# A change to a kernel

A Trainium2 kernel in raw Bass for eight cores. Each change is traced through the code before it is run; then its result is given, and at the end why.

## The inputs

From the reference program:

~~~python
kernel_name = 'mk_audio_tower_d1_tok_aud1d768_r4_ddd79c'
~~~

The reference program's inputs, by name, type and shape, before any split over the cores:

~~~text
x: float32 [8, 120000]
L0_tok_conv_w0: float32 [128, 1, 10]
L0_tok_ln_g0: float32 [128]
L0_tok_ln_b0: float32 [128]
L0_tok_conv_w1: float32 [128, 128, 3]
L0_tok_ln_g1: float32 [128]
L0_tok_ln_b1: float32 [128]
L0_tok_conv_w2: float32 [128, 128, 3]
L0_tok_ln_g2: float32 [128]
L0_tok_ln_b2: float32 [128]
L0_tok_conv_w3: float32 [128, 128, 3]
L0_tok_ln_g3: float32 [128]
L0_tok_ln_b3: float32 [128]
L0_tok_conv_w4: float32 [128, 128, 3]
L0_tok_ln_g4: float32 [128]
L0_tok_ln_b4: float32 [128]
L0_tok_conv_w5: float32 [128, 128, 2]
L0_tok_ln_g5: float32 [128]
L0_tok_ln_b5: float32 [128]
L0_tok_conv_w6: float32 [128, 128, 2]
L0_tok_ln_g6: float32 [128]
L0_tok_ln_b6: float32 [128]
L0_tok_fln_g: float32 [128]
L0_tok_fln_b: float32 [128]
L0_tok_proj_w: float32 [128, 192]
L0_tok_proj_b: float32 [192]
L0_attn_w_qkv: float32 [576, 192]
L0_attn_w_proj: float32 [192, 192]
L0_attn_b_proj: float32 [192]
L0_ffn_gate_weight: float32 [8, 192]
L0_ffn_gate_bias: float32 [8]
L0_ffn_w1: float32 [8, 128, 192]
L0_ffn_w2: float32 [8, 192, 128]
L0_ffn_w3: float32 [8, 128, 192]
L0_ffn_sw1: float32 [128, 192]
L0_ffn_sw2: float32 [192, 128]
L0_ffn_sw3: float32 [128, 192]
~~~

## The kernel

This version passes the check below. Parts that the changes do not touch are left out, as marked.

~~~python
# ... lines 1 to 3 stand in the diff
import concourse.bass as bass
from concourse import mybir
f32 = mybir.dt.float32
f16 = mybir.dt.float16
bf16 = mybir.dt.bfloat16
i32 = mybir.dt.int32
ACT = mybir.ActivationFunctionType
ALU = mybir.AluOpType
AX = mybir.AxisListType
CH = 128
BATCH, POS_ALL = 8, 374
CORES = 8
POS = -(-POS_ALL // CORES)
POS_PAD = POS + 1
SAMPLES = 320
X_ALL = 120000
TAPS = [10, 3, 3, 3, 3, 2, 2]
STEP0 = 4096
LAYER_COLS = [STEP0 >> l for l in range(6)]
STEPS = BATCH * POS_PAD * 64 // STEP0
BN = 6
EPS_SUM = CH * 1e-5
ROOT_CH = math.sqrt(CH)
QUAD, HALF = 4, 2
COLS = 512
XROWS = HALF * TAPS[0] * QUAD
SROWS = 3 * TAPS[0] * QUAD
X_LEN = STEP0 * (STEPS + 2) + 8
FRONT_SIZES = {"mask": XROWS, "chunk_sum": 8, "w0": CH, "w0_rows": QUAD * CH, "take_high": 1}
FRONT_COLS = sum(FRONT_SIZES.values())
FRONT_ENDS = np.cumsum(list(FRONT_SIZES.values())).tolist()
FRONT = {name: slice(end - size, end) for (name, size), end in zip(FRONT_SIZES.items(), FRONT_ENDS)}
MAGIC = float(0x5F1FFFF9)
NEWTON1 = (-0.703952253, 0.703952253 * 2.38924456)
NEWTON2 = (-0.5 * (1 + 3.2e-7), 1.5 * (1 + 3.2e-7))
G0, G1, G2, G3 = range(4)
FIRST = {G0: 1, G1: 1, G2: 1, G3: 2}
LAST = {G0: STEPS, G1: STEPS, G2: STEPS, G3: STEPS + 3}
UNITS = [("L0", 6), ("L0", 7), (G2, 0), (G2, 1), ("L0", 0), ("L0", 1), (G0, 0), ("L0", 2), (G0, 1), ("L0", 3),
         (G1, 0), ("L0", 4), (G1, 1), ("L0", 5), (G3, 0), (G3, 1)]
BEHIND = [1] * 4 + [0] * 12
UNIT = {kind: u for u, kind in enumerate(UNITS)}
BANK = [0, 1, 2, 0, 1, 2, 0, 1, 2, 0, 1, 2, 0, 1, 2, 1]
STAGE = [u % 4 for u in range(16)]
VECTOR_CASTS = [[], [UNIT[G2, 1]], [], [], [UNIT[G3, 0]]]
VECTOR_HIGH = [u for place in VECTOR_CASTS for u in place]
TILES = {G0: [(1, t) for t in range(8)], G1: [(1, t) for t in range(8, 16)],
# ... lines 51 to 62 stand in the diff
    return 0 if kind == "L0" else FIRST[kind]
def last_step(kind):
    return STEPS - 1 if kind == "L0" else LAST[kind]
def active(kind, s):
    return first_step(kind) <= s <= last_step(kind)
def layer_active(layer, s):
    return layer not in TAIL_STEPS or TAIL_STEPS[layer][0] <= s <= TAIL_STEPS[layer][1]
def tiles_of(g, s):
    return [(n, layer, t) for n, (layer, t) in enumerate(TILES[g]) if active(g, s) and layer_active(layer, s)]
def half_tiles(g, s, b):
    return [n for n, _, _ in tiles_of(g, s) if n // 4 == b]
def unit_active(u, s):
    kind, b = UNITS[u]
    return active(kind, s) if kind == "L0" else bool(half_tiles(kind, s, b))
def half_order(s):
    return (1, 0) if s > STEPS else (0, 1)
def halves(g):
    return [(s, b) for s in range(FIRST[g], LAST[g] + 1) for b in half_order(s) if half_tiles(g, s, b)]
def half_count(g, s, b):
    return halves(g).index((s, b)) + 1 if (s, b) in halves(g) else step_count(g, s)
def step_count(g, s):
    return sum(x <= s for x, _ in halves(g))
def halo_made(layer, n):
    kind = HALO_UNIT[layer][0]
    return all(active(kind, s) and layer_active(layer, s) for s in (n - 1, n))
def halo_count(layer, n):
    return sum(halo_made(layer, x) for x in range(n + 1))
def in_order(u, s):
    return ORDER.index((u, s)) + 1
def units_at(n):
    units = [u for u in range(16) if unit_active(u, n - BEHIND[u])]
    return units if n <= STEPS else sorted(units, key=lambda u: (UNITS[u] == (G3, 0), u))
# ... lines 95 to 105 left out
def conv_tower(nc, d, keep):
    lasting, gain_s, WH, WL, H5, M, bias, ones, wt, loads, splits = keep
    ident, gains = lasting[:, 0:128], lasting[:, 128:144]
    ctx = ExitStack()
    with ctx:
        def sb(name, shape, dt=f32):
            return ctx.enter_context(nc.sbuf_tensor(name, shape, dt))
        def ps(name, shape):
            return ctx.enter_context(nc.psum_tensor(name, shape, f32))
        def sem(name):
            return ctx.enter_context(nc.semaphore(name))
# ... lines 117 to 130 left out
        gram = sb("gram", [XROWS, XROWS])
        W0P = sb("w0_stacked", [SROWS, QUAD, CH], f16)
# ... lines 133 to 137 left out
        raw = [sb(f"raw_{n}", list(hi.shape)) for n, (_, hi, _) in enumerate(splits)]
        S = sb("windows_stacked", [SROWS, HALF, COLS], f16)
        H = [sb(f"act{l}", [128, 2, LAYER_COLS[l] + 2], f16) for l in range(5)]
# ... lines 141 to 146 left out
        PT1 = sb("proj_turned1", [128, 128])
        PT2 = sb("proj_turned2", [D2, 128])
        PB1 = sb("proj_b_turned1", [128, BROWS])
        PB2 = sb("proj_b_turned2", [D2, BROWS])
# ... lines 151 to 158 stand in the diff
        consts_in = sem("consts_in")
        w1_in = sem("layer_1_w_in")
        w_in = sem("w_in")
        lasting_in = sem("lasting_in")
# ... lines 163 to 172 left out
        join_in = sem("join_weights_in")
        proj_c = sem("proj_centred_done")
        proj_t = sem("proj_turned_done")
        proj_k = sem("proj_turns_kept")
# ... lines 177 to 190 stand in the diff
        z_ready = sem("z_ready")
        q_ready = sem("q_ready")
        v_ready = sem("v_ready")
        rx_ready = sem("rx_ready")
        r_ready = sem("r_ready")
        xn_done = sem("xn_done")
# ... lines 197 to 204 stand in the diff
        gelu_done = sem("gelu_done")
        high_done = {of: sem(f"high_done_{name}") for of, name in ((True, "vector"), (False, "scalar"))}
        low_done = sem("low_done")
        halo = [sem(f"halo{l}") for l in range(5)]
# ... lines 209 to 211 left out
        def every_target(u):
            kind, k = UNITS[u]
            if kind == "L0":
                return [(0, 1 + COLS * k, 0, COLS)]
            if kind == G0:
                return [(1, 1 + COLS * k, 0, COLS)]
            if kind == G1:
                return [(1, 1 + 1024 + COLS * k, 0, COLS)]
            if kind == G2:
# ... lines 221 to 228 left out
        def high_half(eng, u, n):
            s = n - BEHIND[u]
            eng.wait_ge(gelu_done, in_order(u, s))
            kind, part = UNITS[u]
            reader, at = {"L0": (G0 if part < 4 else G1, s), G0: (G2, s - 1), G1: (G2, s - 1),
                          G2: (G3, s), G3: (G3, s)}[kind]
            if at >= FIRST[reader]:
                half = {G2: 0, G3: 1}.get(kind)
                eng.wait_ge(y_ready[reader], step_count(reader, at) if half is None else half_count(reader, at, half))
# ... lines 238 to 240 left out
            for layer, col, c, cols in unit_target(u, s):
                dst, src = act_cols(layer, 0, col, cols, s), A[STAGE[u]][:, c:c + cols]
# ... lines 243 to 260 left out
        def keep_halo(eng, layer, n, reader, count):
            if not halo_made(layer, n):
                return
            eng.wait_ge(y_ready[reader], count)
            wait_low(eng, UNIT[HALO_UNIT[layer]], n - 1)
            last = LAYER_COLS[layer]
            (nc.vector if n > STEPS else nc.gpsimd).tensor_tensor(
                H[layer][:, :, 0:1], H[layer][:, :, last:last + 1], zeros[:], ALU.add).then_inc(halo[layer], 1)
# ... lines 269 to 277 left out
        def _(sp):
            sp.dma_start(front[:], d["front"]).then_inc(consts_in, 16)
            def load_windows(g):
                for j in range(HALF):
                    for k5 in range(2):
                        p = j * 40 + k5 * 20
                        start = (g + 1) * STEP0 + j * 2048 + k5
                        src = d["x5"][:, start:start + 2048]
                        sp.dma_start(X[p:p + 20, :], src.rearrange("k (q n) -> k q n", q=QUAD)).then_inc(x_in, 16)
            def stack_windows(j, g):
                for part, row in ((0, 0), (0, 80), (1, 40)):
                    if row == 0:
# ... lines 290 to 292 left out
                    sp.dma_start(S[row:row + 40, j, :], XHL[j * 40:j * 40 + 40, part, :]).then_inc(s_in[j], 16)
# ... lines 294 to 300 left out
            def step(n):
                if n <= STEPS:
                    if n >= 1:
                        sp.wait_ge(e_ready, in_order(UNIT["L0", 7], n - 1))
                    stack_windows(1, n - 1)
                if not active("L0", n):
                    return
                sp.wait_ge(e_ready, in_order(UNIT["L0", 3], n))
# ... lines 309 to 316 stand in the diff
                step(n)
                for dst, src, done in later[n * share:(n + 1) * share]:
                    sp.dma_start(dst, src).then_inc(done, 16)
            sp.wait_ge(x_in, 64 * (STEPS + 2))
            for j in range(HALF):
                sp.wait_ge(s_in[j], stacked(j, STEPS - 1))
            sp.wait_ge(later_in, 16 * (len(loads) - JOIN_LOADS))
        @block.tensor
        def _(pe):
            pe.wait_ge(lasting_in, 16)
            pe.wait_ge(w0_centred, 1)
            nc.tensor.transpose(GB[:, 0:TAPS[0]], w0c[:], ident[0:TAPS[0], 0:TAPS[0]]).then_inc(w0_turned, 1)
            pe.wait_ge(w0_expanded, 1)
            nc.tensor.matmul(GB[0:XROWS, 0:XROWS], w0x[:], w0x[:], start=True, stop=True).then_inc(w0_turned, 1)
            pe.wait_ge(w0_expanded, 2)
            def gram_z(g):
# ... lines 333 to 335 left out
                nc.tensor.matmul(GB[0:XROWS, :], gram[:], X[:], start=True, stop=True).then_inc(z_ready, 1)
# ... lines 337 to 342 left out
            def gram_r(g):
                pe.wait_ge(rx_ready, g + 2)
# ... lines 345 to 353 left out
            def conv(g, s, first=0, count=8, begins=None):
# ... lines 355 to 359 left out
                if begins:
                    before, at = {G0: (G3, s - 1), G1: (G2, s - 1), G3: (G0, s), G2: (G1, s)}[g]
                    if step_count(before, at):
                        pe.wait_ge(scaled[before], step_count(before, at))
# ... lines 364 to 367 left out
                for n, layer, t in mine:
                    at = s if g == G2 else s - 1
                    v = {1: UNIT["L0", t // 2], 2: UNIT[(G0, G1)[t // 4 % 2], t // 2 % 2],
                         3: UNIT[G2, t // 2 % 2], 4: UNIT[G3, 0], 5: UNIT[G3, 1]}[layer]
                    if t % 2 == 0:
                        wait_low(pe, v, at)
                    taps = TAPS[layer]
                    w = 3 * (layer - 1)
                    src = H[layer - 1]
# ... lines 377 to 383 left out
                    if n == half_tiles(g, s, n // 4)[-1]:
                        last.then_inc(y_ready[g], 1)
# ... lines 386 to 389 left out
            def turn(g, b, n):
# ... lines 391 to 394 left out
                pe.wait_ge(scaled[g], half_count(g, s, b))
# ... lines 396 to 471 left out
            def turn_projection():
                pe.wait_ge(proj_c, 2)
                pe.wait_ge(xn_done, STEPS + 1)
# ... lines 475 to 478 left out
            def with_qkv(dst, w1, w2, cols):
                nc.tensor.matmul(dst, w1[:], wt["qkv1"][:, cols], start=True, stop=False)
                nc.tensor.matmul(dst, w2[:], wt["qkv2"][:, cols], start=False, stop=True).then_inc(qkv_made, 1)
# ... lines 482 to 484 left out
            n = STEPS + 1
            turn_projection()
            conv(G3, n, 4, 3, begins=True)
            turn(G2, 0, n)
            turn(G2, 1, n)
            pe.wait_ge(proj_k, 4)
            with_qkv(join_q, PT1, PT2, slice(0, D))
            conv(G3, n, 0, 4)
            with_qkv(join_bias_q, PB1, PB2, slice(0, D))
            turn(G3, 1, n)
            with_qkv(join_bias_kv, PB1, PB2, slice(D, 3 * D))
            with_qkv(join_kv, PT1, PT2, slice(D, 3 * D))
            turn(G3, 0, n)
            keep_busy(FILL["layer 3 gelu"])
            n = STEPS + 2
            conv(G3, n, 4, 3, begins=True)
            keep_busy(FILL["layer 4 norm"])
            turn(G3, 1, n)
            keep_busy(FILL["layer 4 gelu"])
            n = STEPS + 3
            conv(G3, n, 4, 3, begins=True)
# ... lines 506 to 522 stand in the diff
            def chained(ins):
                done[0] += 1
                ins.then_inc(setup, 1)
                dve.wait_ge(setup, done[0])
            dve.wait_ge(consts_in, 16)
            chained(nc.vector.reduce_sum(w0sum[:], w0, AX.X))
            chained(nc.vector.tensor_scalar(w0sum[:], w0sum[:], -1.0 / CH, None, ALU.mult))
            nc.vector.tensor_tensor(w0c[:], w0, w0sum[:].to_broadcast([TAPS[0], CH]), ALU.add).then_inc(w0_centred, 1)
            chained(nc.vector.reduce_sum(row_sum[:], w0_rows, AX.X))
            nc.vector.tensor_scalar(row_sum[:], row_sum[:], -1.0 / CH, None, ALU.mult).then_inc(row_mean, 1)
            dve.wait_ge(w0_turned, 1)
            nc.vector.tensor_copy(
                w0x[:].rearrange("p (j k q) -> p j k q", j=HALF, q=QUAD),
                GB[:, 0:TAPS[0]].unsqueeze(1).unsqueeze(3).to_broadcast([128, HALF, TAPS[0], QUAD]),
            ).then_inc(w0_expanded, 1)
            dve.wait_ge(w0_turned, 2)
            nc.vector.tensor_tensor(gram[:], GB[0:XROWS, 0:XROWS], mask, ALU.mult).then_inc(w0_expanded, 1)
# ... lines 540 to 559 stand in the diff
                    dve.wait_ge(e_ready, in_order(UNIT["L0", QUAD - 1], 0))
                for j in range(HALF):
                    if g >= 0 and stacked(j, g - 1):
                        dve.wait_ge(s_in[j], stacked(j, g - 1))
                nc.vector.tensor_tensor(XN[:], GB[0:XROWS, :], X[:], ALU.mult).then_inc(xn_done, 1)
                dve.wait_ge(xn_done, g + 2)
# ... lines 566 to 584 stand in the diff
                    return
                before, at = {G0: (G3, s - 1), G3: (G0, s), G1: (G2, s - 1), G2: (G1, s)}[g]
                v = UNIT[before, b]
# ... lines 588 to 628 stand in the diff
                        high_half(dve, u, n)
            gram_q(-1)
            first = slice(0, TAPS[1])
            rest = slice(TAPS[1], 16)
# ... lines 633 to 639 stand in the diff
            chained(nc.vector.tensor_scalar(Wsum[:, first], Wsum[:, first], -1.0 / CH, None, ALU.mult))
            chained(nc.vector.tensor_tensor(W[:, first, :], W[:, first, :],
                                            Wsum[:, first].unsqueeze(2).to_broadcast([128, TAPS[1], CH]), ALU.add))
            chained(nc.vector.tensor_copy(WH[:, first, :], W[:, first, :]))
# ... lines 644 to 668 stand in the diff
                for w, mean, centred in ((wt["proj"], p_mean, Pc), (wt["proj_b"], pb_mean, pbc)):
                    chained(nc.vector.reduce_sum(mean[:], w[:], AX.X))
                    yield
                    chained(nc.vector.tensor_scalar(mean[:], mean[:], -1.0 / D, None, ALU.mult))
                    yield
                    nc.vector.tensor_tensor(centred[:], w[:], mean[:].to_broadcast(list(w.shape)), ALU.add).then_inc(proj_c, 1)
                    yield
                out_bias, low = slice(3 * D, 5 * D), slice(32, BROWS)
                chained(nc.vector.tensor_copy(bias[:, out_bias], wt["out_bias"][:]))
                yield
                nc.vector.tensor_tensor(bias[low, out_bias], wt["out_bias"][low, :], bias[low, out_bias], ALU.subtract)
# ... lines 680 to 717 stand in the diff
            low = slice(32, BROWS)
# ... lines 719 to 728 stand in the diff
            nc.scalar.activation(probe[:, 1:2], probe[:, 0:1], ACT.Gelu)
            act.wait_ge(row_link, 1)
            nc.scalar.activation(row_high[:], w0_rows, ACT.Copy).then_inc(row_link, 1)
            act.wait_ge(w_centred, 1)
            nc.scalar.activation(WH[:, TAPS[1]:, :], W[:, TAPS[1]:, :], ACT.Copy).then_inc(w_high, 1)
            act.wait_ge(lasting_in, 16)
            nc.scalar.activation(gain_s[:], gains[:, 0:8], ACT.Copy, scale=ROOT_CH).then_inc(gains_ready, 1)
            act.wait_ge(gains_ready, 1)
            act.wait_ge(act_zero, 2)
            def gelu(u, n):
                s = n - BEHIND[u]
                act.wait_ge(e_ready, in_order(u, s))
                prev = previous_user(STAGE, u, n)
                if prev:
                    wait_low(act, prev[0], prev[1])
                for layer, _, c, cols in unit_target(u, s):
# ... lines 745 to 750 stand in the diff
                        gelu(u, n)
# ... lines 752 to 764 stand in the diff
                             (PB1[:, 0:BROWS:32], join_turns[:, 256:257].to_broadcast([128, 2])),
                             (PB2[:, 0:BROWS:32], join_turns[0:D2, 257:258].to_broadcast([D2, 2]))):
# ... lines 767 to 774 stand in the diff
                if n == STEPS + 1:
                    act.wait_ge(qkv_made, 1)
                    nc.scalar.activation(M[:, 0:D], join_q, ACT.Copy)
                    act.wait_ge(qkv_made, 2)
                    nc.scalar.activation(bias[:, 0:D], join_bias_q, ACT.Copy).then_inc(bias_rounded, 1)
                    act.wait_ge(qkv_made, 3)
                    nc.scalar.activation(bias[:, D:3 * D], join_bias_kv, ACT.Copy).then_inc(bias_rounded, 1)
                    act.wait_ge(qkv_made, 4)
                    nc.scalar.activation(M[:, D:3 * D], join_kv, ACT.Copy)
# ... lines 784 to 789 stand in the diff
            for t, value in ((ones, 1.0), (PB1, 0.0), (PB2, 0.0)):
# ... lines 791 to 796 stand in the diff
            pool.wait_ge(row_link, 1)
            pool.wait_ge(row_link, 2)
            third = slice(0, SROWS // 3)
            nc.gpsimd.tensor_tensor(w0_low[:], w0_rows[third], row_high[third], ALU.subtract)\
                .then_inc(row_link, 1)
            pool.wait_ge(row_link, 3)
            nc.gpsimd.tensor_tensor(row_high[:], row_high[:], take_high.unsqueeze(2).to_broadcast([SROWS, QUAD, CH]),
# ... lines 804 to 818 stand in the diff
                        keep_halo(pool, 1, n, G2, step_count(G2, n - 1))
                    if kind == (G3, 0):
                        keep_halo(pool, 2, n, G3, step_count(G3, n))
                        keep_halo(pool, 3, n, G3, step_count(G3, n))
# ... lines 823 to 836 stand in the diff
GPOS = POS_PAD // GROUPS
TOK = BATCH * GPOS
NTOK = GROUPS * TOK
# ... lines 840 to 872 left out
def tokens_part(nc, keep, wt, out, S, link, out_left):
# ... lines 874 to 876 left out
    with ctx:
        def sb(name, shape, dt=f32):
            return ctx.enter_context(nc.sbuf_tensor(name, shape, dt))
# ... lines 880 to 893 left out
        VN = [sb(f"values_normed_halves{k}", [TOK, GROUPS, HEADS, VSLOT], f16) for k in range(2)]
        ident16 = sb("ident_f16", [128, 128], f16)
        Q = sb("queries", [GPOS, GROUPS, HEADS, SLOT])
        raw = sb("values_as_they_come", [TOK, GROUPS, D])
# ... lines 898 to 916 left out
        stats = sb("tstats", [TOK, 2, BN])
# ... lines 918 to 934 left out
        def wait_high(eng, n):
            eng.wait_ge(S["ex"], n + 1)
            eng.wait_ge(S["p_high_a" if n in SCALAR_HIGH else "p_high"], sum((u in SCALAR_HIGH) == (n in SCALAR_HIGH) for u in range(n + 1)))
# ... lines 938 to 951 left out
        def pair(banks, g):
            return B[banks[g // 2]][:, g % 2 * D:g % 2 * D + D]
        @block.tensor
        def _(pe):
# ... lines 956 to 958 left out
            def turn(src, bank, width, sem_):
# ... lines 960 to 988 left out
            for at, banks in ((D, (3, 2)), (0, (0, 1))):
                for g in range(GROUPS):
                    o = pair(banks, g)
                    nc.tensor.matmul(o, z[:, g_cols(g)], M[:, D + at:2 * D + at], start=True, stop=False)
                    nc.tensor.matmul(o, ones[:], bias[:, D + at:2 * D + at], start=False, stop=True).then_inc(S["qkv"], 1)
# ... lines 994 to 1028 left out
            for k in range(2):
                pe.wait_ge(S["mask"], k + 1)
                for made in ("vn", "vn_h") if k == 0 else ("vn_r",):
                    pe.wait_ge(S[made], 1)
# ... lines 1033 to 1060 left out
            def mix(g):
                pe.wait_ge(S["v_split"], 2)
                for done, made in (("p_high", False), ("p_high_a", True)):
                    pe.wait_ge(S[done], sum((u in SCALAR_HIGH) == made for u in range(CHUNK * (g + 1))))
                pe.wait_ge(S["p_low_v"], sum(u not in POOL_LOW for u in range(CHUNK * (g + 1))))
                pe.wait_ge(S["p_low_p"], sum(u in POOL_LOW for u in range(CHUNK * (g + 1))))
# ... lines 1067 to 1089 left out
            def out_proj(g):
                pe.wait_ge(S["ot_s"], 2 * (g + 1))
                nc.tensor.matmul(pair(KEPT, g), XT1[:, g_cols(g)], wt["op1"][:], start=False, stop=False)
                nc.tensor.matmul(pair(KEPT, g), XT2[:, g_cols(g)], wt["op2"][:], start=False, stop=(g != 0)).then_inc(S["op"], 1)
# ... lines 1094 to 1102 left out
            for g in range(GROUPS):
                pe.wait_ge(S["xn"], g + 1)
                for bank, width, cols in zip(NORMED_BANKS[g // 2], (128, D2), (slice(0, 128), slice(128, D))):
                    nc.tensor.transpose(B[bank][0:width, g_cols(g % 2)], xn[:, g, cols], ident).then_inc(S["yt"], 1)
# ... lines 1107 to 1156 left out
        def _(act):
            A = nc.scalar.activation
            act.wait_ge(S["e6"], 1)
            A(h6[:].rearrange("c (g b j) -> c b g j", g=GROUPS, b=BATCH),
              B[2][:, 0:NTOK].rearrange("c (b g j) -> c b g j", g=GROUPS, b=BATCH), ACT.Gelu, scale=gain_s[:, 6:7], bias=gains[:, 14:15]).then_inc(S["h6"], 1)
            for g in range(GROUPS):
                act.wait_ge(S["fl_e"], g + 1)
                A(z[:, g_cols(g)], B[FINAL_BANKS[g]][:, 0:TOK], ACT.Identity, scale=gain_s[:, 7:8], bias=gains[:, 15:16]).then_inc(S["z"], 1)
            act.wait_ge(S["tiny"], 1)
            A(tiny[:, 1:2], tiny[:, 0:1], ACT.Exp)
            for bank, some in ((3, slice(0, 2)), (2, slice(2, 3))):
                act.wait_ge(S["qkv"], some.stop)
                o = B[bank][:, 0:(some.stop - some.start) * D].rearrange("p (g c) -> p g c", c=D)
                A(v2[:, some, :], o, ACT.Square).then_inc(S["square"], 1)
                A(raw[:, some, :], o, ACT.Copy).then_inc(S["v_raw"], 1)
            act.wait_ge(S["r2"], 1)
            act.wait_ge(S["padded"], 3)
            for g in range(GROUPS):
                act.wait_ge(S["qkv"], GROUPS + max(g + 1, 2))
                A(K[:, g, :, 0:HD], pair((0, 1), g).rearrange("p (h d) -> p h d", h=HEADS), ACT.Copy,
                  scale=r2[:, g:g + 1]).then_inc(S["k_s"], 1)
            act.wait_ge(S["qkv"], 3 * GROUPS)
            for g in range(GROUPS):
                A(Q[:, g, :, 0:HD], pair((6, 7), g)[0:GPOS, :].rearrange("p (h d) -> p h d", h=HEADS), ACT.Copy,
                  scale=r2[0:GPOS, g:g + 1]).then_inc(S["q_s"], 1)
            act.wait_ge(S["kt"], 1)
            A(KT[0][:], B[0][:, 0:NTOK], ACT.Copy).then_inc(S["kt_s"], 1)
            act.wait_ge(S["vn_f"], 1)
            A(VN[0][:].rearrange("p g h d -> p (g h) d")[:, :, HD:2 * HD], vn[:], ACT.Copy).then_inc(S["vn_h"], 1)
            for c in range(1, CHUNKS):
                act.wait_ge(S["kt"], c + 1)
                A(KT[c][:], B[c][:, 0:NTOK], ACT.Copy).then_inc(S["kt_s"], 1)
            act.wait_ge(S["qt"], 1)
            for h in range(CHUNK):
                A(QB[:, :, h, :], B[7][:, 0:GROUPS * CHUNKS * GPOS].rearrange("p (n q) -> p n q", q=GPOS), ACT.Copy,
                  scale=wt["slots"][:, h:h + 1]).then_inc(S["qb"], 1)
            for k, p in VT_SCALAR:
                act.wait_ge(S["vt"], 3 * k + p + 1)
                A(VT[k][:, 2 * p:2 * p + 2, :], turned_values(k, p), ACT.Copy).then_inc(S["vt_s"], 1)
            for n in range(len(UNITS_VV)):
# ... lines 1197 to 1201 left out
                if n in SCALAR_HIGH:
                    A(unit_weights(0, n), scores, ACT.Exp, scale=0.25).then_inc(S["p_high_a"], 1)
                A(Pf[n % len(Pf)], scores, ACT.Exp, scale=0.25).then_inc(S["ex"], 1)
                for k, rows in enumerate((128, 64)):
                    if n == QX_AT[k]:
                        act.wait_ge(S["s0in"], k + 1)
                        A(S0[0:rows, k, :], S0[0:rows, k, :], ACT.Exp, scale=0.25).then_inc(S["ex0"], 1)
                if n == QW_AT:
                    for g in range(GROUPS):
                        act.wait_ge(S["p0t"], max(g + 1, 2))
                        A(P[0][:, g, :, 0:GPOS], query_weights_turned(g), ACT.Copy).then_inc(S["p0_high"], 1)
            A(tiny[:, 1:2], tiny[:, 0:1], ACT.Sigmoid)
            for g in range(GROUPS):
                act.wait_ge(S["ot"], 2 * (g + 1))
                A(XT1[:, g_cols(g)], B[MIXED_BANKS[g]][:, 0:TOK], ACT.Copy).then_inc(S["ot_s"], 1)
                A(XT2[:, g_cols(g)], B[MIXED_BANKS[g]][0:D2, TOK:2 * TOK], ACT.Copy).then_inc(S["ot_s"], 1)
            for n, some in enumerate((slice(0, 2), slice(2, 3))):
                cols, wide = slice(some.start * TOK, some.stop * TOK), slice(0, (some.stop - some.start) * TOK)
                act.wait_ge(S["yt"], 2 * some.stop)
                A(YH[:, cols], B[NORMED_BANKS[n][0]][:, wide], ACT.Copy).then_inc(S["yh"], 1)
                A(YS[0:D2, cols], B[NORMED_BANKS[n][1]][0:D2, wide], ACT.Copy).then_inc(S["yh"], 1)
            act.wait_ge(S["xn"], GROUPS)
            for n, some in enumerate((slice(0, 2), slice(2, 3))):
                A(h0[:, some, :], B[KEPT[n]][:, 0:(some.stop - some.start) * D].rearrange("p (g d) -> p g d", d=D), ACT.Copy).then_inc(S["h0"], 1)
# ... lines 1226 to 1233 left out
        def _(dve):
            v = nc.vector
            count = [0]
            def chained(ins):
                count[0] += 1
                ins.then_inc(link, 1)
                dve.wait_ge(link, count[0])
            def rsqrt(source, n, low=None, eps=None, factor=1.0, dst=None, done=None):
                x, y0, xy, a, y1 = (t[:, 0:n] for t in rt)
                y1 = y1 if dst is None else dst
# ... lines 1244 to 1257 left out
            squares = halves[:, :, 2]
# ... lines 1259 to 1266 left out
            v.tensor_tensor(TA[:], B[0][:, 0:NTOK].rearrange("p (g c) -> p g c", g=GROUPS),
                            r[:, 0:GROUPS].unsqueeze(2).to_broadcast([TOK, GROUPS, CH]), ALU.mult).then_inc(S["t6"], 1)
# ... lines 1269 to 1290 left out
            v.tensor_tensor(vn[:], raw[:].rearrange("p g (h d) -> p (g h) d", h=HEADS),
                            r.unsqueeze(2).to_broadcast([TOK, GROUPS * HEADS, HD]), ALU.mult).then_inc(S["vn_f"], 1)
            dve.wait_ge(S["vn_f"], 1)
            first, second = (VN[k][:].rearrange("p g h d -> p (g h) d") for k in range(2))
            high, low = first[:, :, 0:HD], first[:, :, 2 * HD:3 * HD]
            chained(v.tensor_copy(high, vn[:]))
            v.tensor_tensor(low, vn[:], high, ALU.subtract).then_inc(S["vn"], 1)
# ... lines 1298 to 1341 left out
            def normed_low(n, some):
                cols, wide = slice(some.start * TOK, some.stop * TOK), slice(0, (some.stop - some.start) * TOK)
# ... lines 1344 to 1378 left out
            def before(x, k, n, order, pairs):
                shape = [TOK, GROUPS, n, n]
# ... lines 1381 to 1414 left out
        def _(pool):
# ... lines 1416 to 1446 left out
        def _(sp):
# ... lines 1448 to 1451 left out
JOIN_LOADS = 5
WEIGHTS = {
# ... lines 1454 to 1458 left out
def audio_tower(nc, d, out):
    ctx = ExitStack()
    with ctx:
        def sb(name, shape, dt=f32):
            return ctx.enter_context(nc.sbuf_tensor(name, shape, dt))
        S = {n: ctx.enter_context(nc.semaphore("s_" + n)) for n in TOKEN_SIGNALS}
        link = ctx.enter_context(nc.semaphore("token_link"))
# ... lines 1466 to 1468 left out
        WH = sb("conv_w_high", [128, 16, CH], f16)
        WL = sb("conv_w_low", [128, 16, CH], f16)
        M = sb("proj_qkv", [128, 3 * D])
# ... lines 1472 to 1475 left out
        src = {
# ... lines 1477 to 1481 left out
        loads = [(wt[n][:], src[n]) for n in WEIGHTS]
        splits = []
        for n, shape in SPLIT.items():
            for part, rows in (("a", 128), ("b", D2))[:1 if n == "w2" else 2]:
                hi = sb(f"w_{n}{part}_high", [128, *shape], f16)
                lo = sb(f"w_{n}{part}_low", [rows, *shape], f16)
                wt[f"{n}{part}h"], wt[f"{n}{part}l"] = hi, lo
                srcs = [(0, d[n][0:128])] if part == "a" else [(0, d[n][128:D]), (D2, d[n][128:D])]
# ... lines 1490 to 1493 left out
def layout(inputs):
# ... lines 1495 to 1529 left out
    place = np.arange(TOK)[:, None] % GPOS == np.arange(GPOS)[None, :]
    near_v = np.concatenate([place, np.where(place, 0.0, -VV_FAR)], axis=1).astype(np.float32)
    earlier = np.tril(np.ones((EXPERTS, EXPERTS), np.float32), -1).reshape(1, -1)
    made = {
# ... lines 1534 to 1542 left out
    made = {k: np.ascontiguousarray(a) for k, a in made.items()}
# ... lines 1544 to 1558 left out
~~~

## The check

Each version is built for the chip and then run in the instruction-level simulator with its race detector on. The run must end, and the outputs must be finite and agree with the reference within bounds. A version can fail by a data race, a semaphore race, a deadlock, NaN or inf, wrong values, a read of memory that it has not written, or a refusal by the build. The simulator fills memory that was never written with NaN and refuses most reads of bytes that still belong to an earlier tile. The race detector takes semaphore waits and drains, with what follows from them, as order. Queue order serves between TensorE's matmuls and transposes, except in the row-tile case below; on another engine it does not order a compute instruction's write after an earlier compute instruction's read, whatever the distance. It also counts as data races, when nothing orders them, two engines on one PSUM bank and 32-partition quadrant, reads included; two matmuls from different row tiles of one tiling mode into one bank and quadrant; and two Pool instructions in which different Q7 cores both read or both write the same 16 partitions, the cores being counted from each operand's start partition. A wait on an engine's compute instruction covers its earlier compute instructions. Most reads of SBUF or PSUM bytes last written under another tensor's name are refused, padding included.

## Change 1, to the kernel above

~~~diff
--- before.py
+++ after.py
@@ -1,3 +1,4 @@
+import itertools
 import math
 from contextlib import ExitStack
 import numpy as np
@@ -51,12 +52,14 @@
          G2: [(2, t) for t in range(8)],
          G3: [(3, t) for t in range(4)] + [(4, 0), (4, 1), (5, 0)]}
 YPAIR = {G0: 0, G1: 1, G3: 0, G2: 1}
-SPLIT_STEPS = {STEPS + 1: [0, 1, 2, 3, 4], STEPS + 2: [5, 6]}
-JOIN_STEP, JOIN_GROUPS, JOIN_AT = 2, (G0, G1), (2,)
+SPLIT_STEPS = {2: [0, 1, 2], 3: [3], 4: [4], 5: [5], 6: [6]}
+SPLIT_EXPERTS = 3
+SPLIT_BEHIND = [("L0", 7), ("L0", 1), (G0, 1), (G1, 0), ("L0", 5)]
+JOIN_STEP = 4
 FILL = {"layer 3 gelu": 8, "layer 4 norm": 6, "layer 4 gelu": 6, "layer 5 norm": 6, "layer 5 gelu": 6,
         "layer 6 norm": 10, "layer 6 gelu": 2, "last norm": 12, "experts norm": 8, "experts input": 4}
-GRAM_OPS, GRAM_FROM = 7, 3
-EARLY_OPS = 2
+ROOT_BEFORE = {("L0", 6): (G2, 1), (G2, 0): (G0, 0), (G0, 0): (G1, 0), ("L0", 3): (G3, 0)}
+GRAM_ROOT_BEFORE = ("L0", 5)
 TAIL_STEPS = {3: (2, STEPS + 1), 4: (3, STEPS + 2), 5: (4, STEPS + 3)}
 HALO_UNIT = [("L0", 7), (G1, 1), (G2, 1), (G3, 0), (G3, 1)]
 def first_step(kind):
@@ -151,8 +154,12 @@
         zeros = sb("zeros", [128, 2, 1], f16)
         A = [sb(f"gelu{k}", [128, COLS]) for k in range(4)]
         T = [sb(f"scaled{k}", [128, 8, CH]) for k in range(2)]
-        stats = sb("stats", [128, 4, BN])
-        rs = {k: [sb(f"rsqrt_{k}_{n}", [128, w]) for n in range(5)] for k, w in (("g", 8), ("x", 32))}
+        stats = [sb(f"stats{g}", [128, 4, BN]) for g in range(4)]
+        padded = [sb(f"padded_squares{g}", [128, 8]) for g in range(4)]
+        roots = [sb(f"one_over_root{g}", [128, 8]) for g in range(4)]
+        power = sb("minus_half", [128, 32])
+        gram_squares = sb("window_squares", [128, 32])
+        gram_roots = sb("window_roots", [128, 32])
         Y = [ps(f"Y{k}", [128, 8, CH]) for k in range(2)]
         E = [ps(f"E{k}", [128, COLS]) for k in range(3)]
         GB = ps("gram_bank", [128, COLS])
@@ -177,14 +184,13 @@
         qkv_made = sem("proj_qkv_made")
         bias_cleared = sem("bias_buffers_cleared")
         bias_rounded = sem("bias_high_done")
-        raw_in = sem("raw_in")
+        raw_in = [sem(f"raw_in{n}") for n in range(len(splits))]
         mean_ready = sem("conv_w_mean_ready")
         row_mean = sem("w0_rows_mean_ready")
         first_weights = sem("layer_1_weights_ready")
         probe_zero = sem("table_probe_zero")
         split_high = sem("split_high_done")
         tail_low = sem("tail_low_done")
-        tail_link = sem("tail_link")
         row_link = sem("w0_rows_link")
         w_centred = sem("conv_w_centred")
         w_high = sem("conv_w_high_done")
@@ -197,8 +203,12 @@
         xhl_done = sem("xhl_done")
         s_in = [sem(f"s_in{j}") for j in range(HALF)]
         xhigh = sem("xhigh_done")
-        gram_link = sem("gram_link")
-        link = {g: sem(f"norm_link{g}") for g in range(4)}
+        gram_summed = sem("gram_summed")
+        gram_rooted = sem("gram_rooted")
+        summed = {g: sem(f"stats_ready{g}") for g in range(4)}
+        rooted = {g: sem(f"root_ready{g}") for g in range(4)}
+        power_set = sem("minus_half_set")
+        eps_added = sem("eps_added")
         y_ready = {g: sem(f"y_ready{g}") for g in range(4)}
         scaled = {g: sem(f"scaled{g}") for g in range(4)}
         e_ready = sem("e_ready")
@@ -309,8 +319,8 @@
                 stack_windows(0, n)
                 sp.wait_ge(xn_done, n + 2)
                 load_windows(n + 1)
-            later = [(dst, src, join_in) for dst, src in loads[:JOIN_LOADS]]
-            later += [(w[row:row + src.shape[0]], src, raw_in) for w, (srcs, _, _) in zip(raw, splits) for row, src in srcs]
+            later = [(w[row:row + src.shape[0]], src, raw_in[n]) for n, (w, (srcs, _, _)) in enumerate(zip(raw, splits)) for row, src in srcs]
+            later += [(dst, src, join_in) for dst, src in loads[:JOIN_LOADS]]
             later += [(dst, src, later_in) for dst, src in loads[JOIN_LOADS:]]
             share = -(-len(later) // STEPS)
             for n in range(STEPS + 1):
@@ -506,17 +516,19 @@
             keep_busy(FILL["layer 5 norm"])
             turn(G3, 1, n)
             keep_busy(FILL["layer 5 gelu"])
-        def rsqrt_ops(tiles, source, n, at=0):
-            x, y0, xy, a, y1 = (t[:, at:at + n] for t in tiles)
-            v = nc.vector
-            yield lambda: v.tensor_scalar(x, source, 0.0, EPS_SUM, ALU.max, ALU.add)
-            yield lambda: v.tensor_scalar(y0.bitcast(i32), x.bitcast(i32), -0.5, MAGIC, ALU.mult, ALU.add)
-            yield lambda: v.tensor_tensor(xy, x, y0, ALU.mult)
-            yield lambda: v.scalar_tensor_tensor(a, xy, NEWTON1[0], y0, ALU.mult, ALU.mult)
-            yield lambda: (v.scalar_tensor_tensor(y0, a, NEWTON1[1], y0, ALU.add, ALU.mult),
-                           v.scalar_tensor_tensor(xy, a, NEWTON1[1], xy, ALU.add, ALU.mult))[-1]
-            yield lambda: v.scalar_tensor_tensor(a, xy, NEWTON2[0], y0, ALU.mult, ALU.mult)
-            yield lambda: v.scalar_tensor_tensor(y1, a, NEWTON2[1], y0, ALU.add, ALU.mult)
+        def every_square(g, wide):
+            squares = stats[g][:].rearrange("p a (t x) -> p (a t) x", x=3)[:, :, 2]
+            return squares[:, wide]
+        def root_pieces(g, s):
+            bs = [b for b in half_order(s) if half_tiles(g, s, b)]
+            together = [bs] if s <= STEPS and (g, s) != (G2, STEPS) else [[b] for b in bs]
+            for some in together:
+                places = [n for b in some for n in half_tiles(g, s, b)]
+                yield slice(min(places) // 2 * 2, max(places) // 2 * 2 + 2), some
+        def every_piece(g):
+            return [(s, wide, bs) for s in range(FIRST[g], LAST[g] + 1) for wide, bs in root_pieces(g, s)]
+        def root_count(g, s, b):
+            return [n + 1 for n, (at, _, bs) in enumerate(every_piece(g)) if at == s and b in bs][0]
         @block.vector
         def _(dve):
             done = [0]
@@ -540,20 +552,14 @@
             def gram_q(g):
                 dve.wait_ge(z_ready, g + 2)
                 nc.vector.tensor_tensor(Q[:], GB[0:XROWS, :], X[:], ALU.mult).then_inc(q_ready, 1)
-            def gram_rsqrt_ops(g):
+            def gram_sum(g):
                 dve.wait_ge(v_ready, g + 2)
-                base = GRAM_OPS * (g + 1)
-                for n, op in enumerate(rsqrt_ops(rs["x"], GB[:, 0:32], 32)):
-                    if n:
-                        dve.wait_ge(gram_link, base + n)
-                    yield op().then_inc(gram_link, 1)
-                dve.wait_ge(gram_link, base + GRAM_OPS)
-                r = rs["x"][4][:].rearrange("p (a q) -> p a q", q=QUAD).unsqueeze(2)
+                nc.vector.tensor_scalar(gram_squares[:], GB[:, 0:32], 0.0, EPS_SUM, ALU.max, ALU.add).then_inc(gram_summed, 1)
+            def gram_expand(g):
+                dve.wait_ge(gram_rooted, g + 2)
+                r = gram_roots[:].rearrange("p (a q) -> p a q", q=QUAD).unsqueeze(2)
                 nc.vector.tensor_copy(RX[:].rearrange("p (a k q) -> p a k q", k=TAPS[0], q=QUAD),
                                       r.to_broadcast([128, 4 * HALF, TAPS[0], QUAD])).then_inc(rx_ready, 1)
-            def gram_rsqrt(g):
-                for _ in gram_rsqrt_ops(g):
-                    pass
             def gram_scale(g):
                 dve.wait_ge(r_ready, g + 2)
                 if g == 0:
@@ -566,19 +572,19 @@
                 nc.vector.tensor_copy(XHL[:, 0, :], XN[:]).then_inc(xhigh, 1)
                 dve.wait_ge(xhigh, g + 2)
                 nc.vector.tensor_tensor(XHL[:, 1, :], XN[:], XHL[:, 0, :], ALU.subtract).then_inc(xhl_done, 1)
-            every_square = stats[:].rearrange("p a (t x) -> p (a t) x", x=3)[:, :, 2]
-            norm_links = {g: [0] for g in range(4)}
-            def statistics(g, s, places, links, count):
+            def statistics(g, s, b):
+                places = half_tiles(g, s, b)
+                if not places:
+                    return
+                dve.wait_ge(y_ready[g], half_count(g, s, b))
                 y = Y[YPAIR[g]]
                 for p in sorted({n // 2 for n in places}):
                     if 2 * p + 1 in places:
                         pair = y[:, 2 * p:2 * p + 2, :].rearrange("p t c -> p c t")
                     else:
                         pair = y[:, 2 * p, :].unsqueeze(2).to_broadcast([128, CH, 2])
-                    made = nc.vector.bn_stats(stats[:, p, :], pair)
-                count[0] += 1
-                made.then_inc(links, 1)
-                dve.wait_ge(links, count[0])
+                    made = nc.vector.bn_stats(stats[g][:, p, :], pair)
+                made.then_inc(summed[g], 1)
             def scale(g, s, b):
                 places = half_tiles(g, s, b)
                 if not places:
@@ -588,41 +594,11 @@
                 before = [x for x in ORDER if x[0] == v and x[1] <= at]
                 if before:
                     dve.wait_ge(e_ready, in_order(*before[-1]))
+                dve.wait_ge(rooted[g], root_count(g, s, b))
                 p = slice(places[0], places[-1] + 1)
                 nc.vector.tensor_tensor(T[YPAIR[g]][:, p, :], Y[YPAIR[g]][:, p, :],
-                                        rs["g"][4][:, p].unsqueeze(2).to_broadcast([128, len(places), CH]),
+                                        roots[g][:, p].unsqueeze(2).to_broadcast([128, len(places), CH]),
                                         ALU.mult).then_inc(scaled[g], 1)
-            def first_statistics(g, s):
-                dve.wait_ge(y_ready[g], half_count(g, s, 0))
-                statistics(g, s, half_tiles(g, s, 0), link[g], norm_links[g])
-            def norm(g, s, and_gram=False, begun=False):
-                if not begun and half_tiles(g, s, 0):
-                    first_statistics(g, s)
-                if half_tiles(g, s, 1):
-                    dve.wait_ge(y_ready[g], half_count(g, s, 1))
-                    statistics(g, s, half_tiles(g, s, 1), link[g], norm_links[g])
-                gram = gram_rsqrt_ops(s) if and_gram else iter(())
-                for n, op in enumerate(rsqrt_ops(rs["g"], every_square, 8)):
-                    norm_links[g][0] += 1
-                    op().then_inc(link[g], 1)
-                    if n >= GRAM_FROM:
-                        next(gram, None)
-                    if g in JOIN_GROUPS and s >= JOIN_STEP and n in JOIN_AT:
-                        next(join, None)
-                    dve.wait_ge(link[g], norm_links[g][0])
-                for b in range(2):
-                    scale(g, s, b)
-                    next(gram, None)
-                for _ in gram:
-                    pass
-            def norm_half_ops(g, s, b, links, made):
-                dve.wait_ge(y_ready[g], half_count(g, s, b))
-                statistics(g, s, half_tiles(g, s, b), links, made)
-                for op in rsqrt_ops(rs["g"], every_square[:, 4 * b:4 * b + 4], 4, 4 * b):
-                    made[0] += 1
-                    op().then_inc(links, 1)
-                    yield
-                    dve.wait_ge(links, made[0])
             def cast(place, n):
                 for u in VECTOR_CASTS[place]:
                     if unit_active(u, n - BEHIND[u]):
@@ -633,7 +609,8 @@
             dve.wait_ge(w_in, 16)
             chained(nc.vector.reduce_sum(Wsum[:, rest], W[:, rest, :], AX.X))
             nc.vector.tensor_scalar(Wsum[:, rest], Wsum[:, rest], -1.0 / CH, None, ALU.mult).then_inc(mean_ready, 1)
-            gram_rsqrt(-1)
+            gram_sum(-1)
+            gram_expand(-1)
             gram_scale(-1)
             dve.wait_ge(w1_in, 16)
             chained(nc.vector.reduce_sum(Wsum[:, first], W[:, first, :], AX.X))
@@ -644,25 +621,38 @@
             nc.vector.tensor_tensor(WL[:, first, :], W[:, first, :], WH[:, first, :], ALU.subtract).then_inc(first_weights, 1)
             def step(n):
                 if active(G2, n - 1):
-                    norm(G2, n - 1, begun=True)
+                    statistics(G2, n - 1, 1)
+                    for b in range(2):
+                        scale(G2, n - 1, b)
                 cast(0, n)
-                if active(G0, n):
-                    norm(G0, n)
-                cast(1, n)
-                if active(G1, n):
-                    norm(G1, n)
-                cast(2, n)
+                for place, g in ((1, G0), (2, G1)):
+                    if active(g, n):
+                        for b in range(2):
+                            statistics(g, n, b)
+                        if n >= JOIN_STEP:
+                            next(join, None)
+                        for b in range(2):
+                            scale(g, n, b)
+                    cast(place, n)
                 if active("L0", n):
                     gram_q(n)
                 if active(G3, n):
-                    norm(G3, n, active("L0", n))
-                elif active("L0", n):
-                    gram_rsqrt(n)
+                    for b in range(2):
+                        statistics(G3, n, b)
+                if n >= JOIN_STEP:
+                    next(join, None)
+                if active("L0", n):
+                    gram_sum(n)
+                if active(G3, n):
+                    for b in range(2):
+                        scale(G3, n, b)
+                if active("L0", n):
+                    gram_expand(n)
                 cast(3, n)
                 if active("L0", n):
                     gram_scale(n)
                 if active(G2, n) and n < STEPS:
-                    first_statistics(G2, n)
+                    statistics(G2, n, 0)
                 cast(4, n)
             def centre_projection():
                 dve.wait_ge(join_in, 16 * JOIN_LOADS)
@@ -680,38 +670,26 @@
             join = centre_projection()
             for n in range(STEPS + 1):
                 step(n)
-            def finish(u, n, between=iter(())):
+            def finish(u, n):
                 if UNITS[u] == (G3, 0):
                     keep_halo(dve, 3, n, G3, half_count(G3, n, 1))
                 if UNITS[u] == (G3, 1):
                     keep_halo(dve, 4, n, G3, half_count(G3, n, 1))
                 if vector_high(u, n - BEHIND[u]):
                     high_half(dve, u, n)
-                    next(between, None)
                 low_half(dve, u, n)
-                next(between, None)
             n = STEPS + 1
             for _ in join:
                 pass
-            other_links = [0]
-            first = norm_half_ops(G2, n - 1, 0, link[G2], norm_links[G2])
-            second = norm_half_ops(G2, n - 1, 1, tail_link, other_links)
-            for _ in first:
-                next(second)
-            scale(G2, n - 1, 0)
-            for _ in second:
-                pass
-            scale(G2, n - 1, 1)
-            early = norm_half_ops(G3, n, 1, link[G3], norm_links[G3])
-            for _ in range(EARLY_OPS):
-                next(early)
-            finish(UNIT[G2, 0], n, early)
-            finish(UNIT[G2, 1], n, early)
-            for _ in early:
-                pass
+            for b in range(2):
+                statistics(G2, n - 1, b)
+            for b in range(2):
+                scale(G2, n - 1, b)
+            statistics(G3, n, 1)
+            finish(UNIT[G2, 0], n)
             scale(G3, n, 1)
-            for _ in norm_half_ops(G3, n, 0, link[G3], norm_links[G3]):
-                pass
+            finish(UNIT[G2, 1], n)
+            statistics(G3, n, 0)
             scale(G3, n, 0)
             finish(UNIT[G3, 1], n)
             finish(UNIT[G3, 0], n)
@@ -719,10 +697,10 @@
             dve.wait_ge(bias_rounded, 2)
             for cols, row in ((slice(D, 3 * D), join_bias_kv), (slice(0, D), join_bias_q)):
                 nc.vector.tensor_tensor(bias[low, cols], row[low], bias[low, cols], ALU.subtract)
-            norm(G3, n + 1)
-            finish(UNIT[G3, 1], n + 1)
-            norm(G3, n + 2)
-            finish(UNIT[G3, 1], n + 2)
+            for at in (n + 1, n + 2):
+                statistics(G3, at, 1)
+                scale(G3, at, 1)
+                finish(UNIT[G3, 1], at)
         @block.scalar
         def _(act):
             act.wait_ge(probe_zero, 1)
@@ -745,6 +723,10 @@
                     ins = nc.scalar.activation(A[STAGE[u]][:, c:c + cols], E[BANK[u]][:, c:c + cols], ACT.Gelu,
                                                scale=gain_s[:, layer:layer + 1], bias=gains[:, 8 + layer:9 + layer])
                 ins.then_inc(gelu_done, 1)
+            def split(n):
+                for k in SPLIT_STEPS.get(n, []):
+                    act.wait_ge(raw_in[k], 16 * len(splits[k][0]))
+                    nc.scalar.activation(splits[k][1][:], raw[k][:], ACT.Copy).then_inc(split_high, 1)
             def step(n):
                 for u in range(16):
                     if unit_active(u, n - BEHIND[u]):
@@ -752,13 +734,11 @@
                     v, at = (u - 1, n) if u else (15, n - 1)
                     if v not in VECTOR_HIGH and unit_active(v, at - BEHIND[v]):
                         high_half(act, v, at)
+                    if UNITS[u] == ("L0", 7):
+                        split(n)
             for n in range(STEPS + 1):
                 step(n)
             high_half(act, 15, STEPS)
-            def split(n):
-                act.wait_ge(raw_in, 16 * sum(len(srcs) for srcs, _, _ in splits))
-                for k in SPLIT_STEPS.get(n, []):
-                    nc.scalar.activation(splits[k][1][:], raw[k][:], ACT.Copy).then_inc(split_high, 1)
             act.wait_ge(proj_t, 1)
             act.wait_ge(bias_cleared, 3)
             for dst, src in ((PT1[:], join_turns[:, 0:128]), (PT2[:], join_turns[0:D2, 128:256]),
@@ -767,8 +747,6 @@
                 nc.scalar.activation(dst, src, ACT.Copy).then_inc(proj_k, 1)
             for n in range(STEPS + 1, STEPS + 4):
                 for u in units_at(n):
-                    if UNITS[u] == (G3, 1):
-                        split(n)
                     gelu(u, n)
                     if not vector_high(u, n - BEHIND[u]):
                         high_half(act, u, n)
@@ -784,6 +762,7 @@
         @block.gpsimd
         def _(pool):
             nc.gpsimd.memset(probe[:], 0.0).then_inc(probe_zero, 1)
+            nc.gpsimd.memset(power[:], -0.5).then_inc(power_set, 1)
             for layer in range(5):
                 nc.gpsimd.memset(H[layer][:, :, 0:1], 0.0)
             nc.gpsimd.memset(H5[:, :, (STEPS + 2) * 128:], 0.0)
@@ -791,6 +770,7 @@
                 nc.gpsimd.memset(t[:], value).then_inc(bias_cleared, 1)
             nc.gpsimd.memset(zeros[:], 0.0).then_inc(act_zero, 2)
             pool.wait_ge(act_zero, 2)
+            pool.wait_ge(power_set, 1)
             pool.wait_ge(row_mean, 1)
             nc.gpsimd.tensor_tensor(w0_rows, w0_rows, row_sum[:].unsqueeze(2).to_broadcast([SROWS, QUAD, CH]), ALU.add)\
                 .then_inc(row_link, 1)
@@ -804,15 +784,50 @@
                                     ALU.mult).then_inc(row_link, 1)
             pool.wait_ge(row_link, 4)
             nc.gpsimd.tensor_tensor(W0P[:], w0_rows, row_high[:], ALU.add).then_inc(w0_stacked, 1)
+            def gram_root(g):
+                pool.wait_ge(gram_summed, g + 2)
+                if g >= 0:
+                    pool.wait_ge(rx_ready, g + 1)
+                nc.gpsimd.tensor_tensor(gram_roots[:], gram_squares[:], power[:], ALU.pow).then_inc(gram_rooted, 1)
+            padded_count = [0]
+            def root(g, s):
+                if not active(g, s):
+                    return
+                for wide, bs in root_pieces(g, s):
+                    pool.wait_ge(summed[g], max(half_count(g, s, b) for b in bs))
+                    nc.gpsimd.tensor_scalar(padded[g][:, wide], every_square(g, wide), 0.0, EPS_SUM, ALU.max, ALU.add)\
+                        .then_inc(eps_added, 1)
+                    padded_count[0] += 1
+                    pool.wait_ge(eps_added, padded_count[0])
+                    nc.gpsimd.tensor_tensor(roots[g][:, wide], padded[g][:, wide], power[:, wide], ALU.pow).then_inc(rooted[g], 1)
+            gram_root(-1)
             rest = slice(TAPS[1], 16)
             pool.wait_ge(mean_ready, 1)
             nc.gpsimd.tensor_tensor(W[:, rest, :], W[:, rest, :], Wsum[:, rest].unsqueeze(2).to_broadcast([128, 16 - TAPS[1], CH]),
                                     ALU.add).then_inc(w_centred, 1)
             pool.wait_ge(w_high, 1)
             nc.gpsimd.tensor_tensor(WL[:, rest, :], W[:, rest, :], WH[:, rest, :], ALU.subtract).then_inc(weights_ready, 1)
+            def split_low(k, cols):
+                _, hi, lo = splits[k]
+                p = lo.shape[0]
+                pool.wait_ge(split_high, k + 1)
+                nc.gpsimd.tensor_tensor(lo[:, cols], raw[k][0:p, cols], hi[0:p, cols], ALU.subtract)
+            def split_pieces(n):
+                for k in SPLIT_STEPS.get(n, []):
+                    wide = splits[k][1].shape[1]
+                    for first in range(0, wide, SPLIT_EXPERTS):
+                        yield k, slice(first, min(first + SPLIT_EXPERTS, wide))
             def step(n):
-                for u in units_at(n):
-                    kind = UNITS[u]
+                pieces = split_pieces(n)
+                for u, kind in enumerate(UNITS):
+                    if kind in ROOT_BEFORE:
+                        g, behind = ROOT_BEFORE[kind]
+                        if (g, n - behind) != (G2, STEPS):
+                            root(g, n - behind)
+                    if kind == GRAM_ROOT_BEFORE and active("L0", n):
+                        gram_root(n)
+                    if not unit_active(u, n - BEHIND[u]):
+                        continue
                     if kind == ("L0", 0):
                         keep_halo(pool, 0, n, G0, step_count(G0, n))
                     if kind == (G0, 0):
@@ -823,14 +838,16 @@
                     if kind == (G3, 1):
                         keep_halo(pool, 4, n, G3, step_count(G3, n))
                     low_half(pool, u, n)
+                    if kind in SPLIT_BEHIND:
+                        for piece in itertools.islice(pieces, 1):
+                            split_low(*piece)
+                for piece in pieces:
+                    split_low(*piece)
             for n in range(STEPS + 1):
                 step(n)
-            for n in sorted(SPLIT_STEPS):
-                for k in SPLIT_STEPS[n]:
-                    _, hi, lo = splits[k]
-                    p = lo.shape[0]
-                    pool.wait_ge(split_high, k + 1)
-                    nc.gpsimd.tensor_tensor(lo[:], raw[k][0:p], hi[0:p], ALU.subtract)
+            root(G2, STEPS)
+            for s in range(STEPS + 1, STEPS + 4):
+                root(G3, s)
 D = 192
 D2 = D - 128
 GROUPS = 3
~~~

### Trace

1. The diff, hunk by hunk.
 - `itertools` import. Tables: `SPLIT_STEPS` over steps 2..6, `JOIN_STEP = 4`, `ROOT_BEFORE`, `GRAM_ROOT_BEFORE`.
 - Buffers: `stats[g]`, `padded[g]`, `roots[g]`, `power`, `gram_squares`, `gram_roots` replace `stats` and `rs`.
 - Semaphores: `raw_in[k]`, `gram_summed`, `gram_rooted`, `summed[g]`, `rooted[g]`, `power_set`, `eps_added` in; `gram_link`, `link`, `tail_link` out.
 - SP: raw weights now load before the join loads.
 - DVE: the Newton chain goes; `statistics`, `scale`, `gram_sum`, `gram_expand` stay; step and tail are reordered.
 - ACT: `split(n)` moves to u=1 of each step.
 - Pool: memset of `power`, `gram_root`, `root`, `split_low` in pieces.

2. Constants. POS = 47, POS_PAD = 48, STEPS = 8·48·64/4096 = 6. G0..G2 run steps 1..6, G3 runs 2..9. Layer 3 runs 2..7, layer 4 runs 3..8, layer 5 runs 4..9.

3. Are unwritten columns read? G3 at s=2 has tiles 0..3 only, so `wide` is 0:4. At s=3, tiles 0..5 give 0:6. At s=4, tile 6 gives 0:8; `bn_stats` on pair 3 takes the broadcast tile, so all six values are written. At s=7 the pieces are 4:8 and then 0:4; at s=8, 4:8; at s=9, 6:8. Every square read was written under `stats[g]`. `power` is set by memset, and `pool.wait_ge(power_set, 1)` precedes any pow.

4. Counts. `statistics` adds one to `summed[g]` per half. G2 does b=0 at the end of step n (n<6), b=1 in step n+1, and both for s=6 in the tail. G3 at 7 goes b=1 then b=0, as `half_order` gives. `root` waits for the largest `half_count` of its piece. `root_count(G3, ...)` is 1..5 for s=2..6, 6 and 7 for s=7 (b=1, b=0), 8, 9. Pool issues the same pieces in the same order, so the counts meet. In the gram chain, setup makes the count 1, and `gram_root(n)` makes n+2, which is what `gram_expand(n)` waits for.

5. Can a buffer be overwritten while read? `stats[g]` at s+1 is written after `scale(g, s, b)` waited on `rooted[g]`, whose pow followed the `eps_added` wait on the stats read. `roots[g]` at s+1 is written behind `summed[g]` of s+1, issued after `scale` of s; the wait covers earlier DVE instructions. `padded[g]` needs a real order between Pool's pow read and Pool's next write: pow → `rooted` → DVE scale → `summed` → Pool. Split pieces in one step use disjoint columns. `gram_squares` is rewritten after `gram_expand(g-1)` waited on `gram_rooted`; `gram_roots` has `pool.wait_ge(rx_ready, g + 1)`. Closed.

6. PSUM. `gram_sum` reads `GB[:, 0:32]`; the PE `gram_r` waits `rx_ready`, incremented by the later expand, which covers that read. Each Y tensor spans two banks, with tiles 0..3 in one and 4..7 in the other. In the tail, `scale(G3, 7, 1)` reads bank one while `conv(G3, n, 0, 4)` writes bank zero. No shared bank arises. Pool touches SBUF only, as the Trainium skill's PSUM page demands ("PSUM — Partial Sum Buffer").

7. Does Pool in-order work form a cycle with DVE in a middle step, n=3? `root(G2,2)` runs before u0, behind Pool's low halves of step 2. The low half of u15 needs ACT's high half, issued after gelu of u0 in step 3; that needs L0 windows from `gram_scale(1)`, already done. After it, DVE scales G2, PE turns u2, and ACT reaches high u1 after gelu u2. Pool lows u0, u1, then `root(G0,3)`. DVE scales G0 and casts u3; ACT reaches high u5 after gelu u6, which needs `scaled[G0]`, given. Pool lows u2..u5, then `root(G1,3)`. Lows u6..u8 need gelu u9, whose stage waits on low u5, done. Then `root(G3,3)`. No cycle.

8. `gram_root(3)` stands before u13, so it needs low u12, hence high u12, hence gelu u13, hence the PE's L0 5 product. DVE's `scale(G3)` precedes `gram_expand`, and its root stands at u9, already passed. Would the PE put `gram_r` before L0 5? Its place is in omitted lines; the old DVE code also made `rx_ready` only after both G3 scales, which fits a place near u14. Gelu u13 needs low u9, which Pool does before the root. At n=0, high u11 is issued at u=12 without a gelu. No printed line closes the cycle.

9. Setup. `gram_root(-1)` waits for `gram_sum(-1)`, which follows `w_in` and `v_ready`. ACT's wait on `w_centred` comes after `row_high`, so Pool reaches the root. Fine.

10. Do the reordered loads arrive? Seven splits with w2 single give 1+2+1+2+1+2+1 = 10 raw transfers, then 5 join loads at indices 10..14. DVE at step 4 waits on `join_in` before `gram_scale(4)`, and SP's step 4 waits on that scale, so all 15 must go out by step 3: share must be at least 4, a list of 19 or more. `proj`, `proj_b`, `out_bias`, `qkv1`, `qkv2`, `op1`, `op2`, `slots` are eight loads used by name, and the tower also makes `near_v`, `earlier` and others; the `WEIGHTS` lines are omitted, and a ninth appears very likely. ACT's step 2 needs transfers 0..3, issued by step 1. `raw_in[k]` is awaited at 16·len(srcs), the full total, so no intermediate value is relied on, as the Trainium skill's "DMA: Bandwidth & Descriptors" requires.

11. Split work. ACT issues k=0..6 in order; Pool waits `split_high` k+1. In step n the first piece stands behind low u1, whose ACT high half comes after `split(n)`. The final loop drains all pieces, and the columns cover `hi.shape[1]`. For lo, partitions start at 0 in both operands.

12. Tail. Pool finishes step 6, then `root(G2,6)` in two pieces, then G3 at 7, 8, 9. DVE statistics of both G2 halves come first, then scales, then `statistics(G3,7,1)`; PE's conv of that half precedes `turn(G2,...)` and needs step-6 lows and `scaled[G0]` of step 6. `finish(G2,1)` precedes `statistics(G3,7,0)`, as its conv needs. Steps 8 and 9 have only half 1, matching the new calls. The join generator, nine nexts then drained, sets `proj_c` as before.

13. Values and legality. max(x,0)+EPS to the power -0.5 is finite and is the root that the Newton steps approximated. Pool takes fp32 SBUF operands; the Trainium skill does not say whether pow is allowed there. SBUF: 800 bytes go, and about 1 KiB comes. About twelve semaphores are added, with an unseen total.

14. Forecast: the riskiest new access is Pool's rewrite of `padded[g]` and `roots[g]`, closed by the `summed` wait behind DVE's `rooted` wait. What remains are the unseen place of `gram_r` and the length of the load list, either of which would show as a deadlock; no printed line makes one. A pass is expected.

Verdict before the run: it passes the check (chance of passing: 82 in 100).

### Result

The version passed the check.

## Why change 1 passed

A near version failed with a semaphore race:

~~~text
SemaphoreRace: Activation (I-3158) waits for semaphore $187 raw_in >= 16, which can be met by SP (I-81) (incremented it to 16) and also by SP (I-105) (incremented it to 128): on hardware the wait may pass after either.
~~~

From that version to this one (the hunks that bear on the fault; 4 others are left out):

~~~diff
--- before.py
+++ after.py
@@ -185,5 +185,5 @@
         bias_cleared = sem("bias_buffers_cleared")
         bias_rounded = sem("bias_high_done")
-        raw_in = sem("raw_in")
+        raw_in = [sem(f"raw_in{n}") for n in range(len(splits))]
         mean_ready = sem("conv_w_mean_ready")
         row_mean = sem("w0_rows_mean_ready")
@@ -320,5 +320,5 @@
                 sp.wait_ge(xn_done, n + 2)
                 load_windows(n + 1)
-            later = [(w[row:row + src.shape[0]], src, raw_in) for w, (srcs, _, _) in zip(raw, splits) for row, src in srcs]
+            later = [(w[row:row + src.shape[0]], src, raw_in[n]) for n, (w, (srcs, _, _)) in enumerate(zip(raw, splits)) for row, src in srcs]
             later += [(dst, src, join_in) for dst, src in loads[:JOIN_LOADS]]
             later += [(dst, src, later_in) for dst, src in loads[JOIN_LOADS:]]
@@ -726,5 +726,5 @@
             def split(n):
                 for k in SPLIT_STEPS.get(n, []):
-                    act.wait_ge(raw_in, 16 * sum(len(srcs) for srcs, _, _ in splits[:k + 1]))
+                    act.wait_ge(raw_in[k], 16 * len(splits[k][0]))
                     nc.scalar.activation(splits[k][1][:], raw[k][:], ACT.Copy).then_inc(split_high, 1)
             def step(n):
~~~

The place most easily broken is the ScalarE copy of each raw weight while later raw transfers are still in flight. The line that keeps it right is `act.wait_ge(raw_in[k], 16 * len(splits[k][0]))`, with `raw_in = [sem(f"raw_in{n}") for n in range(len(splits))]` and the transfer list naming `raw_in[n]`. Each semaphore gains only its own split's increments (16 for an "a" part, 32 for a "b" part), and the wait asks for all of them. No other transfer can supply the count.

The near version had one `raw_in` for every transfer and waited on running totals over `splits[:k + 1]`. Its first wait was for 16, although the message shows SP's I-105 bringing the same semaphore to 128, the count of eight transfers. The message says the wait `>= 16` can be met by I-81 or by I-105. The copy could therefore start on bytes of a transfer that had not landed.

The rule is in the message and also in the Trainium skill's "DMA: Bandwidth & Descriptors": transfers in flight on one semaphore mix their engines' counts, and only a full count shows that the data has landed. The older kernel shared `raw_in` too, but each of its waits asked for the grand total, which is reached only when every transfer has landed.

The new Pool roots hold through `summed`, `eps_added` and `rooted`.

The trace in hindsight. The forecast was right. Step 10 decided it with the full wait per split, though it gave that only a clause. Steps 5 and 7 close the root buffers and the Pool order. Step 7 is false in one detail: for n=3 it lists a low half of u15 from step 2, but `(G3, 1)` has no tiles before step 3, because layer 4 starts there. Step 1 is false in saying that `gram_sum` and `gram_expand` stay: both are new, and together with Pool's `gram_root` they replace `gram_rsqrt_ops` and `gram_rsqrt`.

Step 13 is false in "800 bytes go": `rs` held 5·8·4 + 5·32·4 = 800 bytes, and the old `stats` a further 4·6·4 = 96, so 896 go. The 1 KiB coming is exactly 1024.

Step 8 left the place of `gram_r` to omitted lines. Step 10 guessed the order inside `SPLIT` and a ninth entry of `WEIGHTS`; it needs 19 transfers for a share of 4. The pass settles these doubts, the semaphore total and Pool's pow for the check. Pow on a chip is not run.

To carry over. When one grand-total DMA wait is split into earlier waits per buffer, check that each wait asks for the full sum of the increments it counts, its buffer's included, and that every other increment of its semaphore is ordered after the wait or after those it counts.
